# A change to a kernel

A Trainium2 kernel in raw Bass. Each change is traced through the code before it is run; then its result is given, and at the end why.

## The inputs

From the reference program:

~~~python
kernel_name = 'mk_gnn_resnorm_d4_gnn_r32_4e3367'
~~~

The reference program's inputs, by name, type and shape:

~~~text
x: float32 [3125, 128]
src: int32 [103125]
dst: int32 [103125]
edge_attr_32: float32 [103125, 32]
edge_type_50: int32 [103125]
L0_gnn_W: float32 [128, 128]
L0_gnn_att_src: float32 [4, 32]
L0_gnn_att_dst: float32 [4, 32]
L0_gnn_bias: float32 [128]
L0_gnn_bn_gamma: float32 [128]
L0_gnn_bn_beta: float32 [128]
L0_gnn_ln_gamma: float32 [128]
L0_gnn_ln_beta: float32 [128]
L0_gnn_res_W: float32 [128, 128]
L0_gnn_res_b: float32 [128]
L0_gnn_bnres_gamma: float32 [128]
L0_gnn_bnres_beta: float32 [128]
L1_gnn_W: float32 [128, 128]
L1_gnn_b: float32 [128]
L1_gnn_gamma: float32 [128]
L1_gnn_beta: float32 [128]
L2_gnn_bases: float32 [4, 128, 128]
L2_gnn_comps: float32 [50, 4]
L2_gnn_alpha: float32 [50, 1]
L3_gnn_W1: float32 [160, 256]
L3_gnn_b1: float32 [256]
L3_gnn_g1: float32 [256]
L3_gnn_be1: float32 [256]
L3_gnn_W2: float32 [256, 128]
L3_gnn_b2: float32 [128]
L3_gnn_Wu: float32 [256, 128]
L3_gnn_bu: float32 [128]
L3_gnn_gu: float32 [128]
L3_gnn_beu: float32 [128]
~~~

## The kernel

This version passes the check below. Parts that the changes do not touch are left out, as marked.

~~~python
from contextlib import ExitStack
import concourse.bass as bass
from concourse import mybir
F32 = mybir.dt.float32
BF16 = mybir.dt.bfloat16
F16 = mybir.dt.float16
I32 = mybir.dt.int32
ALU = mybir.AluOpType
ACT = mybir.ActivationFunctionType
AX_X = mybir.AxisListType.X
ENG = mybir.EngineType
P = 128
N, E, D = 3125, 103125, 128
HEADS, HC = 4, 32
EDIM, HID = 32, 256
REL, BASES = 50, 4
NT = -(-N // P)
LAST = N - (NT - 1) * P
NPAD = NT * P
PAD_NODE = NPAD - 1
ET = -(-E // P)
SLOTS = ET + NT - 1
SG = -(-SLOTS // P)
SPAD = SG * P
RING = 10
HALF = RING // 2
ITER = SLOTS // RING
assert ITER * RING == SLOTS
GROUP = HALF
GROUPS = SLOTS // GROUP
LONG = 4
LRING = LONG * GROUP
assert GROUPS * GROUP == SLOTS
RING3 = 3 * RING
ITER3 = SLOTS // RING3 - 1
ADD_AHEAD = 22
EDGE_AHEAD = ADD_AHEAD + 2
BATCH3 = RING3 // 2
INV_STEPS, INV_PER_SLOT, INV_SLOTS = 14, 3, 5
POSITIONS = 10
MS = 5
# ... lines 42 to 44 left out
NACC = 5
TRASH = NPAD
ACC_ROWS = NPAD + P
BIG = 1e30
EPS = 1e-5
STAGES = ["slots_made", "base_max", "att_made", "rows_made", "base_scale", "a_zeros", "edge_values",
# ... lines 51 to 53 left out
STAGE = {name: n + 1 for n, name in enumerate(STAGES)}
VECS = ["att_src", "att_dst", "bias", "bn_g", "bn_b", "ln_g", "ln_b", "res_b", "bnres_g", "bnres_b",
        "b_l1", "g_l1", "be_l1", "bu", "gu", "beu"]
def gnn_stack(nc, x, src_t, dst_t, typ_t, attr_t, W0, resW, vec, W1T, bases, comps, alpha, W1x, W1e, b1, g1, be1,
              W2, b2, Wu, out):
    with ExitStack() as ctx:
        def sb(name, shape, dt=F32):
            return ctx.enter_context(nc.sbuf_tensor(name, shape, dt))
        def sem(name):
            return ctx.enter_context(nc.semaphore(name))
        events = {}
        def ev(name):
            if name not in events:
                events[name] = sem(name)
            return events[name]
        h_dram = nc.dram_tensor("h_dram", (NPAD, D), F32, kind="Internal").ap()
        rows_dram = [nc.dram_tensor(f"rows_dram{k}", (SPAD * P,), F16 if k == 2 else BF16, kind="Internal").ap() for k in range(3)]
        g_dram = nc.dram_tensor("g_dram", (P, SLOTS, D), F32, kind="Internal").ap()
        p_dram = nc.dram_tensor("p_dram", (NPAD, ROW3), F32, kind="Internal").ap()
        slot_dram = [nc.dram_tensor(f"slot_dram{k}", (SPAD, 1), I32, kind="Internal").ap() for k in range(3)]
        acc_dram = [nc.dram_tensor(f"acc_dram{k}", (ACC_ROWS, D), F32, kind="Internal").ap() for k in range(NACC)]
        X = sb("X", [P, NT, D])
        H = sb("H", [P, NT, D])
        ACCB = sb("ACCB", [P, NT * HID])
        T12 = sb("T12", [P, SPAD * 8])
        T1 = T12[:, 0:NT * D].rearrange("p (t f) -> p t f", f=D)
        T2 = T12[:, NT * D:2 * NT * D].rearrange("p (t f) -> p t f", f=D)
        ACC1 = ACCB[:, 0:NT * D].rearrange("p (t f) -> p t f", f=D)
        ACC1B = ACCB[:, NT * D:2 * NT * D].rearrange("p (t f) -> p t f", f=D)
        ACC3 = ACCB[:, 0:NT * HID].rearrange("p (t f) -> p t f", f=HID)
        ARENA = sb("ARENA", [P, SPAD * 21])
        def carve(buf, at, *dims):
            n = 1
            for d in dims:
                n *= d
            names = "abcd"[:len(dims)]
            return buf[:, at:at + n].rearrange("p (" + " ".join(names) + ") -> p " + " ".join(names),
                                               **dict(zip(names[1:], dims[1:])))
        AS = carve(ARENA, 0, SPAD, 4)
        ADAS = carve(ARENA, SPAD * 4, SPAD, 8)
        EXF = carve(ARENA, SPAD * 12, SPAD, 9)
        DR, SR, TR, DL, HI, LO, VALID, FIRST = [carve(ARENA, SPAD * (12 + k), SG, P) for k in range(8)]
        RI = T12[:, 0:3 * SPAD].bitcast(I32).rearrange("p (k g l) -> p k g l", k=3, l=P)
        HII = T12[:, 3 * SPAD:4 * SPAD].bitcast(I32).rearrange("p (g l) -> p g l", l=P)
        ROWB = carve(T12[:, SPAD * 5:SPAD * 6].bitcast(BF16), 0, 2, SG, P)
        ROWH = carve(T12[:, SPAD * 6:SPAD * 6 + SPAD // 2].bitcast(F16), 0, SG, P)
        spread = ACCB[:, 0:6 * HALF * P].bitcast(BF16)
        BCAST = carve(spread, 0, 2, 2, HALF * P)
        OTLO = carve(spread, 4 * HALF * P, 2, HALF, P)
        OTDST = carve(spread, 6 * HALF * P, 2, HALF, P)
        HIA = carve(spread, 8 * HALF * P, 2, HALF, NT)
        PICK = carve(ACCB, 6 * HALF * P, HALF, NT, HEADS)
        LOA0 = carve(T12[:, 0:HALF * P].bitcast(BF16), 0, 2, HALF, P)
        HIA0 = carve(T12[:, HALF * P:HALF * P + HALF * NT + 3].bitcast(BF16), 0, 2, HALF, NT)
        VT, AT = carve(T12, 0, SG, HEADS, P), carve(T12, SPAD * 4, SG, HEADS, P)
        FT = carve(ACCB, 0, SG, HEADS, P)
        MT = carve(ACCB, 0, SPAD, HEADS)
        FIRSTC = T12[:, SPAD * 4:SPAD * 5]
        R_FM, R_LM, R_FD, R_LD, R_LINK, R_W = [ARENA[0:HEADS, SPAD * (12 + k):SPAD * (13 + k)] for k in (1, 2, 3, 4, 5, 8)]
        R_CF, R_CB, R_A = [ACCB[0:HEADS, SPAD * (4 + k):SPAD * (5 + k)] for k in range(3)]
        R_OUT = R_LD
        COEF = carve(ARENA, 0, SPAD, BASES)
        YP = [carve(ARENA[:, o:o + NT * 2 * D].bitcast(F16), 0, NT, BASES * D)
              for o in (SPAD * 4, SPAD * 4 + NT * 2 * D)]
        l1r = SPAD * 4
        OHT = carve(ARENA[:, l1r:l1r + RING * 64].bitcast(BF16), 0, 2, HALF, P)
        OTT = carve(ARENA[:, l1r + RING * 64:l1r + RING * 128].bitcast(BF16), 0, 2, HALF, P)
        SRCROWS = carve(ARENA[:, l1r + RING * 128:l1r + RING * 192].bitcast(F16), 0, 2, HALF * P)
        JUNK = carve(ARENA, l1r + RING * 192, 2, P)
        DUP = carve(ARENA, SPAD * 8, SPAD)
        FIRSTSRC = carve(ARENA, SPAD * 9, SPAD)
        l2r = SPAD * 4 + NT * BASES * D
        OH01 = carve(ACCB, 0, RING, P)
        GX = carve(ACCB, RING * P, LRING, P)
        OH2 = carve(ACCB[:, 3 * MS * P:3 * MS * P + MS * P // 2].bitcast(F16), 0, MS, P)
        OT2 = carve(ACCB[:, 4 * MS * P:5 * MS * P].bitcast(F16), 0, MS, 2, P)
        EQ = carve(ACCB, 0, MS, P)
        MSG2 = carve(ACCB, MS * P, 2, MS, P)
        SRCH = ARENA[:, l2r + 8 * P:l2r + 8 * P + SPAD // 2].bitcast(F16)
        assert l2r + 8 * P + SPAD // 2 <= SPAD * 20
        PN = carve(ARENA, 0, NT, ROW3)
        HC3 = carve(ARENA, 0, RING3, ROW3)
        l3r = RING3 * ROW3
        ZB = carve(ARENA, l3r, MS, HID)
        GE = carve(ARENA, l3r + MS * HID, MS, HID)
        l3r += 2 * MS * HID
        AEW = carve(ARENA, l3r, BATCH3, EDIM)
        l3r += BATCH3 * EDIM
        OHX = carve(ARENA, l3r, 2, MS, P)
# ... lines 143 to 146 left out
        DLC = sb("DLC", [P, SPAD], BF16)
        HIC = sb("HIC", [P, SPAD], BF16)
        LOC = sb("LOC", [P, SPAD], BF16)
        SRC = sb("SRC", [P, SPAD])
        SRCI = sb("SRCI", [P, SPAD], I32)
        TYC = sb("TYC", [P, SPAD], BF16)
        SCI = ARENA[:, SPAD * 20:SPAD * 21].bitcast(I32)
# ... lines 154 to 156 left out
        pcol = sb("pcol", [P, 1])
# ... lines 158 to 163 left out
        VEC = sb("VEC", [P, len(VECS), D])
# ... lines 165 to 181 left out
        ADN = sb("ADN", [P, NT, 8])
        ADNB = carve(ACCB[:, 5000:5000 + 12 * NT].bitcast(BF16), 0, 3, NT, 8)
        zerob = sb("zerob", [P, 2], BF16)
        SMN = carve(T12, 2 * NT * D, 4, NT, 4)
        EXT = carve(T12, 2 * NT * D + 16 * NT, NT, 2 * HEADS + 1)
        DIS = sb("DIS", [P, 2, NT])
        CNT = sb("CNT", [P, NT])
        HAS = sb("HAS", [P, NT])
# ... lines 190 to 198 left out
        SS = sb("SS", [P, 4, RING3])
        GR = sb("GR", [P, RING, D])
# ... lines 201 to 204 left out
        WIDE = ctx.enter_context(nc.psum_tensor("WIDE", [P, 7 * 512], F32))
        LASTB = ctx.enter_context(nc.psum_tensor("LASTB", [P, 512], F32))
        def bank(b, n=512):
            return LASTB[:, 0:n] if b == 7 else WIDE[:, b * 512:b * 512 + n]
        NODES = WIDE[:, 0:NT * D].rearrange("p (t f) -> p t f", f=D)
        SUMS = WIDE[:, 0:POSITIONS * HID].rearrange("p (t f) -> p t f", f=HID)
        EXTP = WIDE[:, NT * D:NT * (D + 2 * HEADS + 1)].rearrange("p (t f) -> p t f", f=2 * HEADS + 1)
        def V(name):
            return VEC[:, VECS.index(name), :]
        def over_tiles(v):
            return v.unsqueeze(1).broadcast_to([P, NT, v.shape[-1]])
        def over_features(v, n=D):
            return v.unsqueeze(2).broadcast_to([P, v.shape[1], n])
# ... lines 218 to 225 left out
        WLOADS = 14 + len(VECS)
        class Chain:
            def __init__(self, eng, s):
                self.eng, self.s, self.n = eng, s, 0
            def __call__(self, ins):
                ins.then_inc(self.s, 1)
                self.n += 1
                self.eng.wait_ge(self.s, self.n)
        ctx.enter_context(nc.allow_non_contiguous_dma(reason="columns of the slot tables, once"))
        block = ctx.enter_context(nc.Block())
        def steps3(engine, body):
            with engine.Fori(0, ITER3) as i:
                for q in range(RING3):
                    body(i, q)
            for q in range(SLOTS - ITER3 * RING3):
                body(ITER3, q)
        def by_groups(engine, body):
            with engine.Fori(0, GROUPS // LONG) as i:
                for g in range(LONG):
                    body(i, g)
            for g in range(GROUPS % LONG):
                body(GROUPS // LONG, g)
        def laps(q):
            return -(-(SLOTS - q) // LRING)
        def before_l1(q):
            return ITER * 16 if q < RING else 0
# ... lines 252 to 254 left out
        def exists(i, q):
            return not isinstance(i, int) or i * RING3 + q < SLOTS
        def fills3(i, q):
            return i * (RING3 // RING) + (q // RING + 1)
        def tile_registers(engine, i, ahead=0, step=RING, n=RING, row=1):
            return nc.values_load_multi_w_load_instructions(
                ttab[0:1, row, bass.ds(i * step + ahead, n)], engines=[engine], min_val=0,
                max_val=NT - 1 if row == 1 else POSITIONS - 1,
                skip_runtime_bounds_check_because="the slot table is clamped to the node tiles when it is made")[1]
        @block.sync
        def _(sp):
            def store_nodes(table, tile):
                return sp.dma_start(table.rearrange("(t p) f -> p t f", p=P), tile)
# ... lines 268 to 271 left out
            w = [(W0s[:, :], W0), (resWs[:, :], resW), (W1Ts[:, :], W1T),
# ... lines 273 to 276 left out
                 (Wus[:, :, :], Wu.rearrange("(k p) f -> p k f", p=P)),
                 (B1[:, 0:HID], b1.partition_broadcast(P)), (G1[:, :], g1.partition_broadcast(P)),
                 (BE1[:, :], be1.partition_broadcast(P)), (b2c[:, :], b2.unsqueeze(1))]
            w += [(VEC[:, k, :], vec[name].partition_broadcast(P)) for k, name in enumerate(VECS)]
            assert len(w) == WLOADS
            for dst, s in w:
                sp.dma_start(dst, s).then_inc(weights_loaded, 16)
# ... lines 284 to 286 left out
            sp.wait_ge(ev("slots_stored"), 48)
            for k in range(3):
                sp.dma_start(ttab[0:1, k, :], slot_dram[k].rearrange("s a -> a s")).then_inc(ev("slots_loaded"), 16)
            sp.wait_ge(stage_done, STAGE["att_made"])
            store_nodes(h_dram, H[:, :, :]).then_inc(ev("h0_stored"), 16)
            sp.wait_ge(stage_done, STAGE["rows_made"])
            for k, rows in enumerate((ROWB[:, 0], ROWB[:, 1], ROWH)):
                sp.dma_start(rows_dram[k].rearrange("(g p l) -> p g l", p=P, l=P), rows).then_inc(ev("rows_stored"), 16)
            sp.wait_ge(ev("rows_stored"), 48)
            with sp.Fori(0, ITER) as i:
                for h in range(2):
                    for q in range(h * HALF, (h + 1) * HALF):
                        sp.wait_ge(landed[q], i * 16 + 16)
                    sp.dma_start(g_dram[:, bass.ds(i * RING + h * HALF, HALF), :], GR[:, h * HALF:(h + 1) * HALF, :]
# ... lines 301 to 304 left out
            for k in range(NACC):
                sp.dma_start(acc_dram[k].rearrange("(t p) f -> p t f", p=P),
                             carve(T12, 0, NT + 1, D)).then_inc(ev("acc_zero_stored"), 16)
            sp.wait_ge(stage_done, STAGE["l1_ready"])
            with sp.Fori(0, ITER) as i:
                for h in range(2):
                    sp.wait_ge(ev("l1_repeats"), i * RING + (h + 1) * HALF)
                    sp.dma_start(SRCROWS[:, h, :], rows_dram[2][bass.ds((i * RING + h * HALF) * P, HALF * P)].partition_broadcast(P)
                                 ).then_inc(ev(f"l1_rows_landed{h}"), 16)
            sp.wait_ge(ev("scatters_done"), 1)
            sp.wait_ge(stage_done, STAGE["l2_mixes_done"])
            sp.wait_ge(ev("l2_gathered"), SLOTS + 3 + MS)
            for k, dst in enumerate([T1, T2, ACC1, ACC1B, H[:, :, :]]):
                sp.dma_start(dst, acc_dram[k][0:NPAD, :].rearrange("(t p) f -> p t f", p=P)).then_inc(ev("acc_loaded"), 16)
            sp.wait_ge(stage_done, STAGE["p_made"])
# ... lines 320 to 322 left out
            def attr_load(i, q):
                if q % RING == 0:
                    edge_tiles[:] = nc.values_load_multi_w_load_instructions(
                        ttab[0:1, 0, bass.ds(i * RING3 + q, RING)], engines=[ENG.SP], min_val=0, max_val=ET - 1,
                        skip_runtime_bounds_check_because="the slot table is clamped to the edge tiles when it is made")[1]
                tile = bass.ds(edge_tiles[q % RING], 1)
                sp.wait_ge(ev("l3_edge_part"), i * RING3 + q + 1)
                sp.dma_start(A3[0:EDIM, q % RING, :], attr_t[tile, :].rearrange("a (f e) -> (a f) e", f=EDIM)
                             ).then_inc(attr_landed[q % RING], 16)
# ... lines 332 to 337 left out
        def _(pool):
# ... lines 339 to 352 left out
            def row_of(j):
                return bass.IndirectOffsetOnAxis(ap=SRCI[:, j:j + 1], axis=0)
# ... lines 355 to 361 left out
            pool.wait_ge(ev("l1_h"), 1)
            pool.memset(T12[:, 0:(NT + 1) * D], 0.0).then_inc(ev("zeros_made"), 1)
            pool.wait_ge(ev("h1_stored"), 16)
            for j in range(SLOTS):
                q = j % LRING
                if j >= LRING and j % GROUP == 0:
                    pool.wait_ge(ev("l1_sums"), (j - LRING) // GROUP + 1 + 2)
                pool.indirect_dma_start(GX[:, q, :], None, h_dram[:, :], row_of(j)).then_inc(l1_landed[q], 16)
            base = before_l2
# ... lines 371 to 380 left out
            for q in range(RING):
                pool.wait_ge(landed[q], base + ITER * 16)
            pool.sem_inc(ev("scatters_done"), 1)
            pool.wait_ge(stage_done, STAGE["x3_made"])
# ... lines 385 to 397 left out
        def _(pe):
            def transpose_nodes(tile):
                for t in range(NT):
                    last = pe.transpose(NODES[:, t, :], tile[:, t, :], ident[:, :])
                return last
            def project(tile_t, w):
                for t in range(NT):
                    last = pe.matmul(NODES[:, t, :], tile_t[:, t, :], w, start=True, stop=True)
                return last
            def node_sums(tile, n):
                pe.wait_ge(bn_in, n)
                pe.matmul(bank(7, D), ones[:, 0:1].broadcast_to([P, P]), whole_tiles_sum, start=True, stop=False)
                last = pe.matmul(bank(7, D), ones[0:LAST, 0:1].broadcast_to([LAST, P]), tile[0:LAST, NT - 1, :], start=False, stop=True)
                last.then_inc(bn_sums, 1)
# ... lines 412 to 423 left out
            pe.transpose(bank(7, P)[0:1, :], wsum[:, 0:1], ident[:, :]).then_inc(ev("base_max_turned"), 1)
            for n, (arr, b) in enumerate([(DL, 2), (SR, 4), (TR, 0), (HI, 2), (LO, 4)]):
                pe.wait_ge(stage_done, STAGE["rows_made"])
                if n >= 3:
# ... lines 428 to 433 left out
            pe.wait_ge(stage_done, STAGE["a_zeros"])
            pe.wait_ge(ev("slots_loaded"), 48)
            with pe.Fori(0, ITER) as i:
                ts = tile_registers(ENG.PE, i)
                for h in range(2):
                    n = i * 2 + h + 1
                    pe.wait_ge(ev("a_onehot"), n + 2)
                    pe.wait_ge(ev("a_picked"), n)
                    pe.wait_ge(ev("a_adas_copied"), n)
                    for k in range(HALF):
                        for part in range(3):
                            pe.matmul(bank(h)[:, k * NT * HEADS:(k + 1) * NT * HEADS], OTLO[:, h, k, :],
                                      ADNB[:, part, :, HEADS:2 * HEADS], start=(part == 0), stop=(part == 2))
                        for part in range(3):
                            last = pe.matmul(bank(2 + h)[:, k * 8:(k + 1) * 8], OTDST[:, h, k, :],
                                             ADNB[:, part, bass.ds(ts[h * HALF + k], 1), :].rearrange("p a b -> p (a b)"),
                                             start=(part == 0), stop=(part == 2))
                    last.then_inc(ev("a_values"), 1)
            pe.wait_ge(stage_done, STAGE["edge_values"])
            for hd in range(HEADS):
                if hd >= 2:
                    pe.wait_ge(ev("as_row_copied"), hd - 1)
                for g in range(SG):
                    last = pe.transpose(WIDE[:, (hd % 2) * 1024 + g * P:(hd % 2) * 1024 + (g + 1) * P],
                                        AS[:, g * P:(g + 1) * P, hd], ident[:, :])
                last.then_inc(ev("as_row"), 1)
            pe.wait_ge(stage_done, STAGE["slot_max_made"])
# ... lines 461 to 482 left out
            def clear_nodes():
                for b in range(7):
                    last = pe.matmul(bank(b), identb[:, :], zerob[:, 0:1].broadcast_to([P, 512]), start=True, stop=False, skip_group_check=True)
                return last
# ... lines 487 to 568 left out
            def turn(j, q):
                pe.wait_ge(ev("l2_onehot"), j + 1)
                pe.wait_ge(ev("l2_turned_copied"), j + 1)
                turned = bank(7, P).bitcast(F16)
                pe.transpose(turned[:, 0:P], OH2[:, q % MS, :], identh[:, :])
                pe.transpose(turned[:, P:2 * P], SRCH[:, bass.ds(j, 1)].broadcast_to([P, P]), identh[:, :]
                             ).then_inc(ev("l2_turned"), 1)
            def gather(j, q, t):
                pe.wait_ge(ev("l2_turned_copied"), j + 2)
                pe.wait_ge(ev("l2_mixed"), j + 1)
                for k, part in enumerate(YP):
                    last = pe.matmul(bank(q % MS), OT2[:, q % MS, 0, :], part[:, bass.ds(t, 1), :].rearrange("p a b -> p (a b)"),
                                     start=(k == 0), stop=(k == 1))
                last.then_inc(ev("l2_gathered"), 1)
# ... lines 583 to 634 left out
            def edge_part(i, q):
                pe.wait_ge(attr_landed[q % RING], fills3(i, q) * 16)
                pe.wait_ge(ev("l3_added"), i * RING3 + q + 1)
                pe.matmul(bank(5 + q % 3, EDGE3), A3[:, q % RING, :], W1es[:, :], start=True, stop=True
                          ).then_inc(ev("l3_edge_part"), 1)
            def sum_step(i, q):
                if q % MS == 0:
                    positions[:] = tile_registers(ENG.PE, i, q, RING3, MS, 2)
                if exists(i, q + EDGE_AHEAD):
                    edge_part(i, q + EDGE_AHEAD)
                j = i * RING3 + q
                if q % MS == 0:
                    pe.wait_ge(ev("l3_onehot"), i * (RING3 // MS) + q // MS + 1)
                pe.wait_ge(ev("l3_gelu"), j + 1 + MS)
                pe.wait_ge(ev("l3_sums_copied"), j + 1)
                pe.matmul(SUMS[:, bass.ds(positions[q % MS], 1), :].rearrange("p a b -> p (a b)"), OHX[:, q // MS % 2, q % MS, :],
                          GE[:, q % MS, :], start=False, stop=False, skip_group_check=True).then_inc(ev("l3_sums"), 1)
# ... lines 652 to 669 left out
        def _(act):
            link = Chain(act, act_step)
            devs = [0]
            def copy(dst, src):
                return act.activation(dst, src, ACT.Copy)
            def deviation(n):
                devs[0] += 1
                act.wait_ge(var_ready, devs[0])
                act.activation(stat[:, 2, 0:n], stat[:, 1, 0:n], ACT.Sqrt).then_inc(dev_ready, 1)
            act.wait_ge(ev("nodes_turned"), 1)
            copy(ACC1B, NODES).then_inc(ev("nodes_turned_copied"), 1)
            for n, (dst, b) in enumerate([(DLC[:, :], 2), (SRC[:, :], 4), (TYC[:, :], 0), (HIC[:, :], 2), (LOC[:, :], 4)]):
                act.wait_ge(ev("column_turned"), n + 1)
                if n == 1:
                    link(copy(SRCI[:, :], WIDE[:, b * 512:b * 512 + SPAD]))
                copy(dst, WIDE[:, b * 512:b * 512 + SPAD]).then_inc(ev("column_copied"), 1)
            act.sem_inc(ev("a_adas_copied"), 2)
            act.wait_ge(ev("rows_stored"), 48)
            act.wait_ge(stage_done, STAGE["a_zeros"])
            def a_rows(i, h):
                act.wait_ge(ev("a_onehot"), i * 2 + h + 1)
                for k in range(2):
                    act.dma_start(BCAST[:, h, k, :], rows_dram[k][bass.ds((i * RING + h * HALF) * P, HALF * P)].partition_broadcast(P)
                                  ).then_inc(ev(f"a_rows_landed{h}"), 16)
            def a_adas(i, h):
                act.wait_ge(ev("a_values"), i * 2 + h + 1)
                copy(ADAS[:, bass.ds(i * RING + h * HALF, HALF), :],
                     bank(2 + h)[:, 0:HALF * 8].rearrange("p (k c) -> p k c", c=8)).then_inc(ev("a_adas_copied"), 1)
            a_rows(0, 0)
            with act.Fori(0, ITER - 1) as i:
                a_rows(i, 1)
                a_adas(i, 0)
                a_rows(i + 1, 0)
                a_adas(i, 1)
            a_rows(ITER - 1, 1)
            a_adas(ITER - 1, 0)
            a_adas(ITER - 1, 1)
            act.wait_ge(stage_done, STAGE["ex_argument"])
            act.activation(EXF[:, :, 0:HEADS], ADAS[:, :, 0:HEADS], ACT.Exp).then_inc(ev("ex"), 1)
            def l0_load(i, g):
                act.wait_ge(ev("l0_sums"), i * LONG + g + 1)
                act.wait_ge(ev(f"g_stored{g % 2}"), (i * (LONG // 2) + g // 2 + 1) * 16)
                act.dma_start(GX[:, g * GROUP:(g + 1) * GROUP, :], g_dram[:, bass.ds(i * LRING + g * GROUP, GROUP), :]
                              ).then_inc(ev(f"l0_loaded{g}"), 16)
            by_groups(act, l0_load)
            act.wait_ge(stage_done, STAGE["loop_argument"])
            act.activation(SMN[:, 1, :, :], SMN[:, 0, :, :], ACT.Exp).then_inc(ev("loop_ex"), 1)
            act.wait_ge(ev("nodes_turned"), 2)
            copy(ACC1, NODES).then_inc(ev("nodes_turned_copied"), 1)
            deviation(D)
            deviation(NT)
# ... lines 721 to 723 left out
            act.wait_ge(ev("nodes_turned"), 3)
            copy(T1, NODES).then_inc(ev("nodes_turned_copied"), 1)
            act.sem_inc(ev("l1_coefs_copied"), 1)
            with act.Fori(0, ITER) as i:
                for h in range(2):
                    n = i * 2 + h + 1
# ... lines 730 to 739 left out
            act.wait_ge(ev("nodes_turned"), 4)
            copy(T2, NODES).then_inc(ev("nodes_turned_copied"), 1)
            for t in range(NT):
                act.wait_ge(ev("l2_y"), t + 1)
                copy(YP[0][:, t, :], bank(t % 4)).then_inc(ev("l2_y_high"), 1)
            act.sem_inc(ev("l2_turned_copied"), 1)
            act.sem_inc(ev("l2_sum_copied"), 2)
            def copy_turned(j, q):
                act.wait_ge(ev("l2_turned"), j + 1 + MS)
                act.wait_ge(ev("l2_gathered"), j + 1)
                act.wait_ge(ev("l2_equal"), j + 1)
                copy(OT2[:, q % MS, :, :].rearrange("p a b -> p (a b)"), bank(7, P).bitcast(F16)).then_inc(ev("l2_turned_copied"), 1)
            def mix_first(j, q):
                act.wait_ge(ev("l2_gathered"), j + 1 + MS)
                act.wait_ge(ev("l2_summed"), j + 1)
                for b in (1, 0):
                    last = act.activation(MSG2[:, b, q % MS, :], bank(q % MS)[:, b * D:(b + 1) * D], ACT.Copy,
                                          scale=COEF[:, bass.ds(j, 1), b:b + 1].rearrange("p a b -> p (a b)"))
                last.then_inc(ev("l2_mixed_first"), 1)
# ... lines 759 to 765 left out
            with act.Fori(0, ITER) as i:
                for q in range(RING):
# ... lines 768 to 770 left out
                    act.wait_ge(landed[q], i * 16 + before_l2)
                    copy(GR[:, q, :], bank(5 + q % 2, D)).then_inc(ev("l2_sum_copied"), 1)
                    copy_turned(j + 4, q + 4)
            deviation(NT)
            act.wait_ge(ev("nodes_turned"), 5)
            copy(T1, NODES).then_inc(ev("nodes_turned_copied"), 1)
            act.wait_ge(ev("w1_turned"), 1)
            link(copy(W1XT.rearrange("p k f -> p (k f)"), bank(0, 2 * P)))
            link(copy(B1T.rearrange("p k f -> p (k f)"), bank(1, 2 * P)))
            copy(W1ET.rearrange("p k f -> p (k f)"), bank(2, 2 * EDIM)).then_inc(ev("w1t_copied"), 1)
            for t in range(NT):
                act.wait_ge(ev("l3_p_copied"), t + 1)
# ... lines 783 to 786 left out
            act.wait_ge(ev("w2_turned"), 1)
            copy(W2T.rearrange("p k f -> p (k f)"), WIDE[:, 0:2 * P]).then_inc(ev("w2t_copied"), 1)
            act.wait_ge(ev("w2u"), 1)
            link(copy(W2U.rearrange("p k f -> p (k f)"), WIDE[:, 0:2 * P]))
            copy(B2U[:, :], WIDE[:, 2 * P:3 * P]).then_inc(ev("w2u_copied"), 1)
            act.sem_inc(ev("l3_gelu"), MS)
            act.sem_inc(ev("l3_sums_copied"), 1)
            def gelu(i, q):
                j = i * RING3 + q
                act.wait_ge(ev("l3_normed"), j + 1)
                act.wait_ge(ev("l3_sums"), j + 1 + MS)
                act.activation(GE[:, q % MS, :], ZB[:, q % MS, :], ACT.Gelu).then_inc(ev("l3_gelu"), 1)
            def copy_sums(i, q):
                if q % MS == 0:
                    places[:] = [tile_registers(ENG.Activation, i, q, RING3, MS, row) for row in (1, 2)]
                act.wait_ge(ev("l3_sums"), i * RING3 + q + 1 + 2 * MS)
                copy(ACC3[:, bass.ds(places[0][q % MS], 1), :].rearrange("p a b -> p (a b)"),
                     SUMS[:, bass.ds(places[1][q % MS], 1), :].rearrange("p a b -> p (a b)")).then_inc(ev("l3_sums_copied"), 1)
            def gelu_step(i, q):
                if exists(i, q + 2):
                    gelu(i, q + 2)
                copy_sums(i, q)
# ... lines 809 to 814 left out
            for n, dst in enumerate((T1, T2)):
                act.wait_ge(ev("l3_turned"), n + 1)
                copy(dst, NODES).then_inc(ev("l3_turned_copied"), 1)
            deviation(NT)
            act.wait_ge(stage_done, STAGE["u_normed"])
# ... lines 820 to 822 left out
        def _(v):
            link = Chain(v, dve_step)
            devs, bns, stages = [0], [0], []
            def made(name):
                assert name == STAGES[len(stages)]
                stages.append(name)
                v.sem_inc(stage_done, 1)
            def tt(out, a, b, op):
                return v.tensor_tensor(out, a, b, op)
            def ts1(out, a, s, op, s2=None, op2=None):
                if op2 is None:
                    return v.tensor_scalar(out, a, s, None, op)
                return v.tensor_scalar(out, a, s, s2, op, op2)
            def inverse_deviation(n):
                devs[0] += 1
                v.wait_ge(dev_ready, devs[0])
                link(v.reciprocal(stat[:, 3, 0:n], stat[:, 2, 0:n]))
# ... lines 840 to 852 left out
            def affine(tile, gain, shift):
                link(tt(tile, tile, over_tiles(gain), ALU.mult))
                link(tt(tile, tile, over_tiles(shift), ALU.add))
# ... lines 856 to 872 left out
            def leaky(out, z):
                return v.scalar_tensor_tensor(out=out, in0=z, scalar=0.2, in1=z, op0=ALU.mult, op1=ALU.max)
# ... lines 875 to 950 left out
            for part in range(3):
                link(v.tensor_copy(ADNB[:, part], ADN[:, :, :] if part == 0 else EXT[:, :, 0:8]))
                if part < 2:
                    link(tt(EXT[:, :, 0:8], ADN[:, :, :] if part == 0 else EXT[:, :, 0:8], ADNB[:, part], ALU.subtract))
            link(v.memset(AS[:, SLOTS:SPAD, :], 0.0))
            link(v.memset(ADAS[:, SLOTS:SPAD, :], 0.0))
            made("a_zeros")
            v.wait_ge(ev("column_copied"), 5)
            link(ts1(SRC[:, :], SRC[:, :], -float(NPAD // 2), ALU.add))
            v.sem_inc(ev("a_onehot"), 2)
            v.sem_inc(ev("a_picked"), 2)
            def a_onehot(i, h):
                n = i * 2 + h + 1
                v.wait_ge(ev(f"a_rows_landed{h}"), i * 32 + 32)
                v.wait_ge(ev("a_picked"), n)
                ts1(OTDST[:, h, :, :].rearrange("p k e -> p (k e)"), BCAST[:, h, 0, :], pcol[:, 0:1], ALU.is_equal)
                ts1(OTLO[:, h, :, :].rearrange("p k e -> p (k e)"), BCAST[:, h, 1, :], pcol[:, 0:1], ALU.is_equal)
                tt(HIA[:, h, :, :], iotab[:, 0:NT].unsqueeze(1).broadcast_to([P, HALF, NT]),
                   HIC[:, bass.ds(i * RING + h * HALF, HALF)].unsqueeze(2).broadcast_to([P, HALF, NT]),
                   ALU.is_equal).then_inc(ev("a_onehot"), 1)
            def a_pick(i, h):
                v.wait_ge(ev("a_values"), i * 2 + h + 1)
                tt(PICK, bank(h)[:, 0:HALF * NT * HEADS].rearrange("p (k t c) -> p k t c", k=HALF, c=HEADS),
                   HIA[:, h, :, :].unsqueeze(3).broadcast_to([P, HALF, NT, HEADS]), ALU.mult).then_inc(ev("a_masked"), 1)
                v.wait_ge(ev("a_masked"), i * 2 + h + 1)
                v.tensor_reduce(AS[:, bass.ds(i * RING + h * HALF, HALF), :], PICK.rearrange("p k t c -> p k c t"),
                                AX_X, ALU.add).then_inc(ev("a_picked"), 1)
            a_onehot(0, 0)
            with v.Fori(0, ITER - 1) as i:
                a_onehot(i, 1)
                a_pick(i, 0)
                a_onehot(i + 1, 0)
                a_pick(i, 1)
            a_onehot(ITER - 1, 1)
            a_pick(ITER - 1, 0)
            v.wait_ge(ev("a_picked"), 2 * ITER + 1)
            a_pick(ITER - 1, 1)
            v.wait_ge(ev("a_picked"), 2 * ITER + 2)
            v.wait_ge(ev("a_adas_copied"), 2 * ITER + 2)
            made("edge_values")
            link(tt(FIRST[:, :, 1:P], DR[:, :, 1:P], DR[:, :, 0:P - 1], ALU.is_equal))
            link(v.memset(FIRST[:, :, 0:1], 0.0))
            link(ts1(AT, FIRST.unsqueeze(2).broadcast_to([P, SG, HEADS, P]), BIG, ALU.mult, -BIG, ALU.add))
            for hd in range(HEADS):
                v.wait_ge(ev("as_row"), hd + 1)
# ... lines 996 to 999 left out
            flat = SPAD * HEADS
            link(v.tensor_tensor_scan(ACCB[:, 0:flat], T12[:, flat:2 * flat], T12[:, 0:flat], -BIG, ALU.add, ALU.max))
            link(ts1(AT[:, :, :, 0:P - 1], FIRST[:, :, 1:P].unsqueeze(2).broadcast_to([P, SG, HEADS, P - 1]), BIG, ALU.mult,
                     -BIG, ALU.add))
            link(v.memset(AT[:, :, :, P - 1:P], -BIG))
            link(v.tensor_tensor_scan(T12[:, 0:flat][:, ::-1], T12[:, flat:2 * flat][:, ::-1], ACCB[:, 0:flat][:, ::-1],
                                      -BIG, ALU.add, ALU.max))
            made("slot_max_made")
            for n, row in enumerate((R_FM, R_LM, R_FD, R_LD)):
                v.wait_ge(ev("end_row"), n + 1)
                b = (n % 2) * 1024
# ... lines 1011 to 1074 left out
            by_groups(v, l0_messages)
            v.wait_ge(ev("l0_sums"), GROUPS + LONG)
            link(v.tensor_copy(DIS[:, 1, :], bank(7, NT)))
            link(v.tensor_copy(EXT[:, :, :], EXTP))
            EXL = SMN[:, 1, :, :]
# ... lines 1080 to 1123 left out
            def l1_types(at, h, n):
                v.wait_ge(ev("l1_types_turned"), n)
                for k in range(HALF):
                    last = ts1(OHT[:, h, k, 0:REL], iotab[:, 0:REL], TYC[:, bass.ds(at + k, 1)], ALU.is_equal)
                last.then_inc(ev("l1_type_onehot"), 1)
            def l1_onehot(i, h):
                v.wait_ge(ev("l1_sums"), i * 2 + h + 1)
                tt(OH01[:, h * HALF:(h + 1) * HALF, :], iota[:, :].unsqueeze(1).broadcast_to([P, HALF, P]),
                   DLC[:, bass.ds(i * RING + h * HALF, HALF)].unsqueeze(2).broadcast_to([P, HALF, P]),
                   ALU.is_equal).then_inc(ev("l1_onehot"), 1)
            l1_types(0, 0, 1)
            with v.Fori(0, ITER) as i:
                for q in range(RING):
# ... lines 1137 to 1145 left out
                    if q % HALF == 1:
                        h = 1 - q // HALF
                        l1_types(i * RING + (q // HALF + 1) * HALF, h, i * 2 + q // HALF + 2)
            v.wait_ge(ev("l1_repeats"), SLOTS + 2 * HALF)
            link(ts1(FIRSTSRC, DUP, 0.5, ALU.is_lt))
            link(v.scalar_tensor_tensor(out=FIRSTSRC, in0=SRC[:, :], scalar=trashcol[:, 1:2], in1=FIRSTSRC,
                                        op0=ALU.subtract, op1=ALU.mult))
            link(ts1(SCI, FIRSTSRC, trashcol[:, 0:1], ALU.add))
            v.wait_ge(ev("l1_coefs_copied"), 2 * ITER + 1)
            made("scatter_rows_made")
            v.wait_ge(ev("l1_sums"), 2 * ITER + 2)
            v.wait_ge(ev("h1_stored"), 16)
            v.wait_ge(ev("acc_zero_stored"), 16 * NACC)
# ... lines 1159 to 1177 left out
            def onehot(j, q):
                v.wait_ge(ev("l2_turned"), j + 1)
                ts1(OH2[:, q % MS, :], iotab[:, :], DLC[:, bass.ds(j, 1)], ALU.is_equal).then_inc(ev("l2_onehot"), 1)
            def equal(j, q):
                v.wait_ge(ev("l2_turned_copied"), j + 2)
                v.wait_ge(ev("l2_summed"), j + 1)
                ts1(EQ[:, q % MS, :], OT2[:, q % MS, 1, :], SRC[:, bass.ds(j, 1)], ALU.is_equal).then_inc(ev("l2_equal"), 1)
            for j in range(5):
                onehot(j, j)
            for j in range(2):
                equal(j, j)
            with v.Fori(0, ITER) as i:
                for q in range(RING):
                    j = i * RING + q
                    def mix(b):
                        v.scalar_tensor_tensor(out=MSG2[:, 0, q % MS, :], in0=bank(q % MS)[:, b * D:(b + 1) * D],
                                               scalar=COEF[:, bass.ds(j, 1), b:b + 1].rearrange("p a b -> p (a b)"),
                                               in1=MSG2[:, 0, q % MS, :], op0=ALU.mult, op1=ALU.add
                                               ).then_inc(ev("l2_mixed" if b == BASES - 1 else "l2_mixing"), 1)
                    v.wait_ge(ev("l2_mixed_first"), j + 1)
                    mix(2)
# ... lines 1199 to 1201 left out
                    mix(3)
            v.wait_ge(ev("l2_equal"), SLOTS + 2 + MS)
            v.wait_ge(ev("l2_turned_copied"), SLOTS + 5)
            made("l2_mixes_done")
            v.wait_ge(ev("acc_loaded"), 16 * NACC)
# ... lines 1207 to 1238 left out
            def add_edge_part(i, q):
                c = q % RING3
                v.wait_ge(ev("l3_edge_part"), i * RING3 + q + 1 + RING)
                v.wait_ge(landed[q % RING], fills3(i, q) * 16 + before_l3)
                tt(HC3[:, c, 0:EDGE3], HC3[:, c, 0:EDGE3], bank(5 + q % 3, EDGE3), ALU.add).then_inc(ev("l3_added"), 1)
# ... lines 1244 to 1269 left out
            def norm(i, q):
                j = i * RING3 + q
                c = q % RING3
                if q % BATCH3 == 0:
                    v.wait_ge(ev("l3_inverse"), (i * 2 + q // BATCH3 + 1) * INV_STEPS)
                v.wait_ge(ev("l3_gelu"), j + 1)
                v.scalar_tensor_tensor(out=ZB[:, q % MS, :], in0=HC3[:, c, 0:HID], scalar=SS[:, 3, c:c + 1], in1=BE1[:, :],
                                       op0=ALU.mult, op1=ALU.add).then_inc(ev("l3_normed"), 1)
            def onehots(i, q):
                g = i * (RING3 // MS) + q // MS
                v.wait_ge(ev("l3_sums"), g * MS + MS)
                tt(OHX[:, q // MS % 2, :, :], iota[:, :].unsqueeze(1).broadcast_to([P, MS, P]),
                   DLC[:, bass.ds(i * RING3 + q, MS)].unsqueeze(2).broadcast_to([P, MS, P]), ALU.is_equal).then_inc(ev("l3_onehot"), 1)
            def slot_step(i, q):
                first = (q + 2 + INV_SLOTS) // BATCH3 * BATCH3
# ... lines 1285 to 1306 left out
            steps3(v, slot_step)
            v.wait_ge(ev("l3_sums_copied"), SLOTS + 1)
            for lo, hi in ((2 * POSITIONS, NT), (POSITIONS, 2 * POSITIONS)):
                link(tt(ACC3[:, lo:hi, :], ACC3[:, lo:hi, :], ACC3[:, lo - POSITIONS:hi - POSITIONS, :], ALU.subtract))
# ... lines 1311 to 1324 left out
def kernel(**inputs):
# ... lines 1326 to 1330 left out
    def feed(name, a):
        a = np.ascontiguousarray(a)
        arrays[name] = a
        return nc.dram_tensor(name, a.shape, mybir.dt.from_np(a.dtype), kind="ExternalInput").ap()
    def tiles_of_edges(a, pad):
        whole = np.full((ET * P,) + a.shape[1:], pad, a.dtype)
        whole[:E] = a
        return whole.reshape((ET, P) + a.shape[1:])
# ... lines 1339 to 1365 left out
    out = nc.dram_tensor("out_0", (N, D), F32, kind="ExternalOutput").ap()
# ... lines 1367 to 1370 left out
~~~

## The check

Each version is built for the chip and then run in the instruction-level simulator with its race detector on. The run must end, and the outputs must be finite and agree with the reference within bounds. A version can fail by a data race, a semaphore race, a deadlock, NaN or inf, wrong values, a read of memory that it has not written, or a refusal by the build. The simulator fills memory that was never written with NaN and refuses most reads of bytes that still belong to an earlier tile. The race detector takes semaphore waits and drains, with what follows from them, as order. Queue order serves between TensorE's matmuls and transposes, except in the row-tile case below; on another engine it does not order a compute instruction's write after an earlier compute instruction's read, whatever the distance. It also counts as data races, when nothing orders them, two engines on one PSUM bank and 32-partition quadrant, reads included; two matmuls from different row tiles of one tiling mode into one bank and quadrant; and two Pool instructions in which different Q7 cores both read or both write the same 16 partitions, the cores being counted from each operand's start partition. A wait on an engine's compute instruction covers its earlier compute instructions. Most reads of SBUF or PSUM bytes last written under another tensor's name are refused, padding included.

## Change 1, to the kernel above

~~~diff
--- before.py
+++ after.py
@@ -26,11 +26,12 @@
 HALF = RING // 2
 ITER = SLOTS // RING
 assert ITER * RING == SLOTS
+ABUFS = 4
 GROUP = HALF
 GROUPS = SLOTS // GROUP
 LONG = 4
 LRING = LONG * GROUP
-assert GROUPS * GROUP == SLOTS
+assert GROUPS * GROUP == SLOTS and GROUPS % ABUFS == 2
 RING3 = 3 * RING
 ITER3 = SLOTS // RING3 - 1
 ADD_AHEAD = 22
@@ -67,7 +68,8 @@
                 events[name] = sem(name)
             return events[name]
         h_dram = nc.dram_tensor("h_dram", (NPAD, D), F32, kind="Internal").ap()
-        rows_dram = [nc.dram_tensor(f"rows_dram{k}", (SPAD * P,), F16 if k == 2 else BF16, kind="Internal").ap() for k in range(3)]
+        pairs_dram = nc.dram_tensor("pairs_dram", (SPAD * 2 * P,), BF16, kind="Internal").ap()
+        src_rows_dram = nc.dram_tensor("src_rows_dram", (SPAD * P,), F16, kind="Internal").ap()
         g_dram = nc.dram_tensor("g_dram", (P, SLOTS, D), F32, kind="Internal").ap()
         p_dram = nc.dram_tensor("p_dram", (NPAD, ROW3), F32, kind="Internal").ap()
         slot_dram = [nc.dram_tensor(f"slot_dram{k}", (SPAD, 1), I32, kind="Internal").ap() for k in range(3)]
@@ -98,7 +100,7 @@
         ROWB = carve(T12[:, SPAD * 5:SPAD * 6].bitcast(BF16), 0, 2, SG, P)
         ROWH = carve(T12[:, SPAD * 6:SPAD * 6 + SPAD // 2].bitcast(F16), 0, SG, P)
         spread = ACCB[:, 0:6 * HALF * P].bitcast(BF16)
-        BCAST = carve(spread, 0, 2, 2, HALF * P)
+        BCAST = carve(T12[:, 0:ABUFS * HALF * P].bitcast(BF16), 0, ABUFS, HALF, 2, P)
         OTLO = carve(spread, 4 * HALF * P, 2, HALF, P)
         OTDST = carve(spread, 6 * HALF * P, 2, HALF, P)
         HIA = carve(spread, 8 * HALF * P, 2, HALF, NT)
@@ -290,8 +292,10 @@
             sp.wait_ge(stage_done, STAGE["att_made"])
             store_nodes(h_dram, H[:, :, :]).then_inc(ev("h0_stored"), 16)
             sp.wait_ge(stage_done, STAGE["rows_made"])
-            for k, rows in enumerate((ROWB[:, 0], ROWB[:, 1], ROWH)):
-                sp.dma_start(rows_dram[k].rearrange("(g p l) -> p g l", p=P, l=P), rows).then_inc(ev("rows_stored"), 16)
+            pairs = pairs_dram.rearrange("(g p k l) -> p g k l", p=P, k=2, l=P)
+            for k in range(2):
+                sp.dma_start(pairs[:, :, k, :], ROWB[:, k]).then_inc(ev("rows_stored"), 16)
+            sp.dma_start(src_rows_dram.rearrange("(g p l) -> p g l", p=P, l=P), ROWH).then_inc(ev("rows_stored"), 16)
             sp.wait_ge(ev("rows_stored"), 48)
             with sp.Fori(0, ITER) as i:
                 for h in range(2):
@@ -309,7 +313,7 @@
             with sp.Fori(0, ITER) as i:
                 for h in range(2):
                     sp.wait_ge(ev("l1_repeats"), i * RING + (h + 1) * HALF)
-                    sp.dma_start(SRCROWS[:, h, :], rows_dram[2][bass.ds((i * RING + h * HALF) * P, HALF * P)].partition_broadcast(P)
+                    sp.dma_start(SRCROWS[:, h, :], src_rows_dram[bass.ds((i * RING + h * HALF) * P, HALF * P)].partition_broadcast(P)
                                  ).then_inc(ev(f"l1_rows_landed{h}"), 16)
             sp.wait_ge(ev("scatters_done"), 1)
             sp.wait_ge(stage_done, STAGE["l2_mixes_done"])
@@ -437,7 +441,7 @@
                 ts = tile_registers(ENG.PE, i)
                 for h in range(2):
                     n = i * 2 + h + 1
-                    pe.wait_ge(ev("a_onehot"), n + 2)
+                    pe.wait_ge(ev("a_onehot"), n + ABUFS)
                     pe.wait_ge(ev("a_picked"), n)
                     pe.wait_ge(ev("a_adas_copied"), n)
                     for k in range(HALF):
@@ -686,24 +690,24 @@
             act.sem_inc(ev("a_adas_copied"), 2)
             act.wait_ge(ev("rows_stored"), 48)
             act.wait_ge(stage_done, STAGE["a_zeros"])
-            def a_rows(i, h):
-                act.wait_ge(ev("a_onehot"), i * 2 + h + 1)
-                for k in range(2):
-                    act.dma_start(BCAST[:, h, k, :], rows_dram[k][bass.ds((i * RING + h * HALF) * P, HALF * P)].partition_broadcast(P)
-                                  ).then_inc(ev(f"a_rows_landed{h}"), 16)
-            def a_adas(i, h):
-                act.wait_ge(ev("a_values"), i * 2 + h + 1)
-                copy(ADAS[:, bass.ds(i * RING + h * HALF, HALF), :],
-                     bank(2 + h)[:, 0:HALF * 8].rearrange("p (k c) -> p k c", c=8)).then_inc(ev("a_adas_copied"), 1)
-            a_rows(0, 0)
-            with act.Fori(0, ITER - 1) as i:
-                a_rows(i, 1)
-                a_adas(i, 0)
-                a_rows(i + 1, 0)
-                a_adas(i, 1)
-            a_rows(ITER - 1, 1)
-            a_adas(ITER - 1, 0)
-            a_adas(ITER - 1, 1)
+            def a_rows(i, b):
+                act.wait_ge(ev("a_onehot"), i * ABUFS + b + 1)
+                act.dma_start(BCAST[:, b].rearrange("p k c e -> p (k c e)"),
+                              pairs_dram[bass.ds((i * ABUFS + b) * HALF * 2 * P, HALF * 2 * P)].partition_broadcast(P)
+                              ).then_inc(ev(f"a_rows_landed{b}"), 16)
+            def a_adas(i, b):
+                act.wait_ge(ev("a_values"), i * ABUFS + b + 1)
+                copy(ADAS[:, bass.ds((i * ABUFS + b) * HALF, HALF), :],
+                     bank(2 + b % 2)[:, 0:HALF * 8].rearrange("p (k c) -> p k c", c=8)).then_inc(ev("a_adas_copied"), 1)
+            for b in range(ABUFS - 1):
+                a_rows(0, b)
+            with act.Fori(0, GROUPS // ABUFS) as i:
+                for b in range(ABUFS):
+                    ahead = b + ABUFS - 1
+                    a_rows(i + ahead // ABUFS, ahead % ABUFS)
+                    a_adas(i, b)
+            for b in range(GROUPS % ABUFS):
+                a_adas(GROUPS // ABUFS, b)
             act.wait_ge(stage_done, STAGE["ex_argument"])
             act.activation(EXF[:, :, 0:HEADS], ADAS[:, :, 0:HEADS], ACT.Exp).then_inc(ev("ex"), 1)
             def l0_load(i, g):
@@ -957,34 +961,35 @@
             made("a_zeros")
             v.wait_ge(ev("column_copied"), 5)
             link(ts1(SRC[:, :], SRC[:, :], -float(NPAD // 2), ALU.add))
-            v.sem_inc(ev("a_onehot"), 2)
+            v.sem_inc(ev("a_onehot"), ABUFS)
             v.sem_inc(ev("a_picked"), 2)
-            def a_onehot(i, h):
-                n = i * 2 + h + 1
-                v.wait_ge(ev(f"a_rows_landed{h}"), i * 32 + 32)
-                v.wait_ge(ev("a_picked"), n)
-                ts1(OTDST[:, h, :, :].rearrange("p k e -> p (k e)"), BCAST[:, h, 0, :], pcol[:, 0:1], ALU.is_equal)
-                ts1(OTLO[:, h, :, :].rearrange("p k e -> p (k e)"), BCAST[:, h, 1, :], pcol[:, 0:1], ALU.is_equal)
+            def a_onehot(i, b):
+                h = b % 2
+                v.wait_ge(ev(f"a_rows_landed{b}"), i * 16 + 16)
+                v.wait_ge(ev("a_picked"), i * ABUFS + b + 1)
+                ts1(OTDST[:, h, :, :], BCAST[:, b, :, 0, :], pcol[:, 0:1], ALU.is_equal)
+                ts1(OTLO[:, h, :, :], BCAST[:, b, :, 1, :], pcol[:, 0:1], ALU.is_equal)
                 tt(HIA[:, h, :, :], iotab[:, 0:NT].unsqueeze(1).broadcast_to([P, HALF, NT]),
-                   HIC[:, bass.ds(i * RING + h * HALF, HALF)].unsqueeze(2).broadcast_to([P, HALF, NT]),
+                   HIC[:, bass.ds((i * ABUFS + b) * HALF, HALF)].unsqueeze(2).broadcast_to([P, HALF, NT]),
                    ALU.is_equal).then_inc(ev("a_onehot"), 1)
-            def a_pick(i, h):
-                v.wait_ge(ev("a_values"), i * 2 + h + 1)
+            def a_pick(i, b):
+                h, n = b % 2, i * ABUFS + b
+                v.wait_ge(ev("a_values"), n + 1)
                 tt(PICK, bank(h)[:, 0:HALF * NT * HEADS].rearrange("p (k t c) -> p k t c", k=HALF, c=HEADS),
                    HIA[:, h, :, :].unsqueeze(3).broadcast_to([P, HALF, NT, HEADS]), ALU.mult).then_inc(ev("a_masked"), 1)
-                v.wait_ge(ev("a_masked"), i * 2 + h + 1)
-                v.tensor_reduce(AS[:, bass.ds(i * RING + h * HALF, HALF), :], PICK.rearrange("p k t c -> p k c t"),
+                v.wait_ge(ev("a_masked"), n + 1)
+                v.tensor_reduce(AS[:, bass.ds(n * HALF, HALF), :], PICK.rearrange("p k t c -> p k c t"),
                                 AX_X, ALU.add).then_inc(ev("a_picked"), 1)
             a_onehot(0, 0)
-            with v.Fori(0, ITER - 1) as i:
-                a_onehot(i, 1)
-                a_pick(i, 0)
-                a_onehot(i + 1, 0)
-                a_pick(i, 1)
-            a_onehot(ITER - 1, 1)
-            a_pick(ITER - 1, 0)
+            with v.Fori(0, GROUPS // ABUFS) as i:
+                for b in range(ABUFS):
+                    a_onehot(i + (b + 1) // ABUFS, (b + 1) % ABUFS)
+                    a_pick(i, b)
+            a_onehot(GROUPS // ABUFS, 1)
+            a_pick(GROUPS // ABUFS, 0)
             v.wait_ge(ev("a_picked"), 2 * ITER + 1)
-            a_pick(ITER - 1, 1)
+            a_pick(GROUPS // ABUFS, 1)
+            v.wait_ge(ev("a_rows_landed2"), (GROUPS // ABUFS + 1) * 16)
             v.wait_ge(ev("a_picked"), 2 * ITER + 2)
             v.wait_ge(ev("a_adas_copied"), 2 * ITER + 2)
             made("edge_values")
~~~

### Trace

1. The diff, in order.
- Constants: `ABUFS = 4`; the assert gains `GROUPS % ABUFS == 2`.
- DRAM: `rows_dram` becomes `pairs_dram` (slot, k, lane) and `src_rows_dram`.
- `BCAST` moves from `spread` in ACCB to T12, four buffers of `HALF, 2, P`.
- Sync: two strided stores plus one plain store to `rows_stored`; the layer-1 row load reads `src_rows_dram`.
- TensorE: the `a_onehot` wait becomes `n + ABUFS`.
- ScalarE: `a_rows`/`a_adas` run by group, loads three groups ahead; semaphores `a_rows_landed0..3`.
- VectorE: `sem_inc(ev("a_onehot"), ABUFS)`, group indexing, strided operands, and a final wait on `a_rows_landed2`.

2. Constants. E = 103125 gives ET = 806. NT = 25, so SLOTS = 830, SG = 7, SPAD = 896, ITER = 83, GROUPS = 166. 166 % 4 = 2, so the assert holds. GROUPS // ABUFS = 41.

3. Shapes. `T12[:, 0:2560]` as BF16 holds 5120 elements, and 4·5·2·128 = 5120. T12 has 7168 words, so the view fits and needs no new space. `BCAST[:, b].rearrange("p k c e -> p (k c e)")` is one contiguous run of 1280, matching the 1280-element slice that is broadcast.

4. DRAM layout. `"(g p k l) -> p g k l"` with index k gives strides 256 for p, 32768 for g, 1 for l, matching `ROWB[:, k]` of [128, 7, 128]. Slot s thus starts at 256·s. Group g reads from g·5·2·128 = 256·5g, which is slot 5g. Within a slot k = 0 was the first array and k = 1 the second; VectorE uses index 0 for OTDST and 1 for OTLO, as it did. The three stores still sum to 48 on `rows_stored`, which sync and ScalarE both wait for. The two interleaved stores touch disjoint 256-byte runs.

5. Load count. The prologue loads groups 0, 1, 2. At i = 0 the loop loads 3, 4, 5, 6; at i = 20, b = 1 the load is (21, 0), group 84; at i = 40, b = 3 it is (41, 2), group 166. Does that one-past-the-end group read unwritten bytes? It covers slots 830 to 834, below SPAD = 896, and the `rows` stores cover all SG·P slots. The bytes are written and never used.

6. Buffer reuse. `act.wait_ge(ev("a_onehot"), i * ABUFS + b + 1)` is g + 1 for group g. With four given at the start, the count after one-hot g is g + 5. So g + 1 means one-hot g − 4 is done, the last reader of buffer g % 4. The increment sits on the HIA instruction, and a wait on it covers the two earlier reads of BCAST. Group 4 needs 5, which is one-hot 0. Closed.

7. Could two loads share one semaphore in flight? The skill's page on DMA warns that a count of 16 per transfer can be filled by a later one. Each buffer has its own semaphore, and load g + 4 is issued only after one-hot g, which itself waited `i * 16 + 16`. Buffer 2 sees groups 2, 6, ..., 166, that is 42 loads, and the tail waits for (41 + 1)·16 = 672. Every value is met exactly.

8. TensorE. For group g, n = g + 1, and `n + ABUFS` = g + 5 is the count after one-hot g. `a_picked` ≥ g + 1 with two given at the start means pick g − 2 is done, freeing bank h. `a_adas_copied` ≥ g + 1 frees bank 2 + h likewise. Parity h = g % 2 agrees with b % 2 because ABUFS is even, so OTLO, OTDST, HIA and the banks match.

9. VectorE order: one-hot 0; then one-hot 1, pick 0, one-hot 2, pick 1, and so on. At i = 40, b = 3: one-hot 164, pick 163. The tail does one-hot 165 and pick 164, then `wait_ge(ev("a_picked"), 167)`, then pick 165. One-hot g + 1 waits `a_picked` ≥ g + 2, so pick g − 1 has finished reading PICK before pick g writes it. For pick 165, 167 = 2 + 165 picks, which covers pick 164. OTDST and OTLO for g are rewritten after pick g − 2, whose `a_values` wait follows the matmuls that read them.

10. Is there a cycle? Before copying group g, ScalarE waits for one-hot g − 1. That needs pick g − 3, hence matmuls g − 3, hence copy g − 5. ScalarE has already issued copies through g − 1. At the end, load 166 waits for 167, which is one-hot 162; copies 163, 164, 165 follow. No cycle.

11. T12 as a new home, before the phase. Words 0 to 2559 overlap RI (words 0 to 2687), LOA0, HIA0, VT and T1. HII, ROWB (4480 on), ROWH, SMN and EXT (6400 on) lie outside. Could the slot-table stores still be in flight? Sync waits `slots_stored` ≥ 48 before it issues the row stores, and ScalarE waits `rows_stored` ≥ 48 before its first load, so those are finished. Earlier VectorE use comes before `made("a_zeros")`, behind linked instructions, and ScalarE waits for that stage. Lines 339 to 352, 412 to 423 and 875 to 950 are left out, so another engine's earlier use of these words cannot be inspected.

12. T12 during and after the phase. Printed code in the phase touches T12 only through BCAST and, before `a_zeros`, EXT. Could T1 data have to survive? The scan right after the phase writes `T12[:, 0:flat]`, words 0 to 3583, so nothing live can lie there past it. The stray load 166 writes buffer 2, words 1280 to 1919, and `v.wait_ge(ev("a_rows_landed2"), ...)` stands before `made("edge_values")`. The `as_row` transposes wait for that stage, and AT's writes follow it on VectorE, so no later write races the load.

13. Operand legality. `ts1(OTDST[:, h, :, :], BCAST[:, b, :, 0, :], pcol[:, 0:1], ...)` has [128, 5, 128] on both sides, element-aligned, with one `[P, 1]` scalar in SBUF. Everything starts at partition 0. All views stay under the name T12, so reading them after the load is not a read under another tensor's name.

14. Names and counts. `rows_dram` does not remain in any printed line. Two more semaphores are taken; the total cannot be formed from the printed lines. The 4-unit `sem_inc` comes from the same engine as the later increments and ahead of them, so each wait value has one source.

15. Weighing. No fault follows from the printed lines. The riskiest new access is the unused load of group 166 into T12, closed by the `a_rows_landed2` wait of 672 ahead of `edge_values`; next is the start of the loads over RI, closed through `rows_stored` and `a_zeros`. What remains is unseen T12 use by another engine. The version is expected to pass.

Verdict before the run: it passes the check (chance of passing: 88 in 100).

### Result

The version passed the check. It also gave the right result on a Trainium2 chip.

## Why change 1 passed

A near version failed with a data race:

~~~text
RaceCondition: Single-core race (core 0)
WRITE(T12) without proper synchronization with prior op WRITE(T12) that updates a_rows_landed2 to 672, but this WRITE only waited on a_rows_landed2 >= 656. The prior op is SDMA packets on HWDGE queue of Activation (qActDynamicHW) engines 0,1,2,3,4,5,6,7,8,9,10,11,12,13,14,15 (#166 on engine 0).
[cut]
~~~

From that version to this one:

~~~diff
--- before.py
+++ after.py
@@ -990,4 +990,5 @@
             v.wait_ge(ev("a_picked"), 2 * ITER + 1)
             a_pick(GROUPS // ABUFS, 1)
+            v.wait_ge(ev("a_rows_landed2"), (GROUPS // ABUFS + 1) * 16)
             v.wait_ge(ev("a_picked"), 2 * ITER + 2)
             v.wait_ge(ev("a_adas_copied"), 2 * ITER + 2)
~~~

The loop's lookahead is the weak place. At the last trip, `a_rows(i + ahead // ABUFS, ahead % ABUFS)` issues group 166, although only groups 0 to 165 exist. It writes BCAST buffer 2, T12 words 1280 to 1919, and no `a_onehot` consumes it. The last one-hot on that buffer is group 162, whose wait is `i * 16 + 16` = 656 at i = 40; load 166 brings the semaphore to 672.

VectorE reuses those words after the phase: the second scan writes `T12[:, 0:flat]`, words 0 to 3583. The near version lacked `v.wait_ge(ev("a_rows_landed2"), (GROUPS // ABUFS + 1) * 16)`, and its message reports exactly this: a write to T12 ordered only after 656, against the load that reaches 672. The message does not name the writing instruction; likely it is the fill of T12 in left-out lines before the scans.

With the line, 42 × 16 = 672 is awaited before `made("edge_values")`, so every later write ordered behind that stage follows the landing. The Trainium skill's DMA page gives the rule: only the full completion count shows that data landed. Whether the missing wait would corrupt a chip run: not run.

The trace in hindsight. The forecast was right. Steps 5, 7 and 12 decided it: they found load 166, counted 42 loads to 672 and closed the open write with the added wait, the same figures as in the near version's message. Two supports are weaker than they sound. Step 12 cites AT's writes, but AT starts at word 3584 and cannot meet buffer 2; the scan range it also gives is what matters. Its "nothing live can lie there past it" rests on left-out lines, since the first scan reads `T12[:, 0:flat]` before the second writes it. Step 11 left unseen T12 users open; the pass settles that for this version.

To carry over. When a prefetch loop is deepened and runs one load past the last consumer, check that something waits for that load's own full semaphore count before its buffer's bytes are reused under another view.
